# Index broadcasts staged in the last tile's gather rows, with PE and ACT work reordered between tiles

A Trainium2 kernel in raw Bass, reviewed for correctness before it was run.

## The reference

~~~python
import numpy as np
import jax
import jax.numpy as jnp
def _softmax(x, axis=-1):
    return jax.nn.softmax(x, axis=axis)
def _gelu(x):
    return jax.nn.gelu(x, approximate=True)
def _silu(x):
    return jax.nn.silu(x)
def _sigmoid(x):
    return jax.nn.sigmoid(x)
def _layernorm(x, axis=-1, eps=1e-05):
    m = jnp.mean(x, axis=axis, keepdims=True)
    v = jnp.var(x, axis=axis, keepdims=True)
    return (x - m) / jnp.sqrt(v + eps)
def _scatter_add(tgt, idx, src, axis=0):
    return tgt.at[idx].add(src)
def _segment_sum(src, seg, n):
    return jax.ops.segment_sum(src, seg, n)
kernel_name = 'mk_dlrm_tower_d1_rec_r8_9914cb'
def setup_inputs(seed: int=0):
    np.random.seed(seed)
    _w = jnp.asarray
    def _rec_inputs():
        import jax
        import jax.numpy as jnp
        _tk = jax.random.key(seed)
        ids = jnp.stack([jax.random.randint(jax.random.fold_in(_tk, 200 + f), (512,), 0, v, jnp.int32) for f, v in enumerate([1250, 12500, 1250, 1000, 1250, 1250, 125000, 12500, 1250, 1000, 1000, 1250, 1000, 12500, 12500, 12500, 12500, 1250, 12500, 12500, 1250, 1250, 1000, 1250, 1250, 1000])], axis=1)
        tbl_0 = 0.05 * jax.random.normal(jax.random.fold_in(_tk, 500 + 0), (1250, 128), jnp.float32)
        tbl_1 = 0.05 * jax.random.normal(jax.random.fold_in(_tk, 500 + 1), (12500, 128), jnp.float32)
        tbl_2 = 0.05 * jax.random.normal(jax.random.fold_in(_tk, 500 + 2), (1250, 128), jnp.float32)
        tbl_3 = 0.05 * jax.random.normal(jax.random.fold_in(_tk, 500 + 3), (1000, 128), jnp.float32)
        tbl_4 = 0.05 * jax.random.normal(jax.random.fold_in(_tk, 500 + 4), (1250, 128), jnp.float32)
        tbl_5 = 0.05 * jax.random.normal(jax.random.fold_in(_tk, 500 + 5), (1250, 128), jnp.float32)
        tbl_6 = 0.05 * jax.random.normal(jax.random.fold_in(_tk, 500 + 6), (125000, 128), jnp.float32)
        tbl_7 = 0.05 * jax.random.normal(jax.random.fold_in(_tk, 500 + 7), (12500, 128), jnp.float32)
        tbl_8 = 0.05 * jax.random.normal(jax.random.fold_in(_tk, 500 + 8), (1250, 128), jnp.float32)
        tbl_9 = 0.05 * jax.random.normal(jax.random.fold_in(_tk, 500 + 9), (1000, 128), jnp.float32)
        tbl_10 = 0.05 * jax.random.normal(jax.random.fold_in(_tk, 500 + 10), (1000, 128), jnp.float32)
        tbl_11 = 0.05 * jax.random.normal(jax.random.fold_in(_tk, 500 + 11), (1250, 128), jnp.float32)
        tbl_12 = 0.05 * jax.random.normal(jax.random.fold_in(_tk, 500 + 12), (1000, 128), jnp.float32)
        tbl_13 = 0.05 * jax.random.normal(jax.random.fold_in(_tk, 500 + 13), (12500, 128), jnp.float32)
        tbl_14 = 0.05 * jax.random.normal(jax.random.fold_in(_tk, 500 + 14), (12500, 128), jnp.float32)
        tbl_15 = 0.05 * jax.random.normal(jax.random.fold_in(_tk, 500 + 15), (12500, 128), jnp.float32)
        tbl_16 = 0.05 * jax.random.normal(jax.random.fold_in(_tk, 500 + 16), (12500, 128), jnp.float32)
        tbl_17 = 0.05 * jax.random.normal(jax.random.fold_in(_tk, 500 + 17), (1250, 128), jnp.float32)
        tbl_18 = 0.05 * jax.random.normal(jax.random.fold_in(_tk, 500 + 18), (12500, 128), jnp.float32)
        tbl_19 = 0.05 * jax.random.normal(jax.random.fold_in(_tk, 500 + 19), (12500, 128), jnp.float32)
        tbl_20 = 0.05 * jax.random.normal(jax.random.fold_in(_tk, 500 + 20), (1250, 128), jnp.float32)
        tbl_21 = 0.05 * jax.random.normal(jax.random.fold_in(_tk, 500 + 21), (1250, 128), jnp.float32)
        tbl_22 = 0.05 * jax.random.normal(jax.random.fold_in(_tk, 500 + 22), (1000, 128), jnp.float32)
        tbl_23 = 0.05 * jax.random.normal(jax.random.fold_in(_tk, 500 + 23), (1250, 128), jnp.float32)
        tbl_24 = 0.05 * jax.random.normal(jax.random.fold_in(_tk, 500 + 24), (1250, 128), jnp.float32)
        tbl_25 = 0.05 * jax.random.normal(jax.random.fold_in(_tk, 500 + 25), (1000, 128), jnp.float32)
        _rk = jax.random.fold_in(_tk, 7)
        r_dense_x = -0.000514642 + 1.00011 * jax.random.normal(jax.random.fold_in(_rk, 101), (512, 128), jnp.float32)
        W_top1 = 0.0456912 * jax.random.normal(jax.random.fold_in(_tk, 801), (479, 512), jnp.float32)
        W_top2 = 0.0441942 * jax.random.normal(jax.random.fold_in(_tk, 802), (512, 256), jnp.float32)
        W_top3 = 0.0625 * jax.random.normal(jax.random.fold_in(_tk, 803), (256, 1), jnp.float32)
        b_top1 = jnp.zeros((512,), jnp.float32)
        b_top2 = jnp.zeros((256,), jnp.float32)
        return (r_dense_x, ids, tbl_0, tbl_1, tbl_2, tbl_3, tbl_4, tbl_5, tbl_6, tbl_7, tbl_8, tbl_9, tbl_10, tbl_11, tbl_12, tbl_13, tbl_14, tbl_15, tbl_16, tbl_17, tbl_18, tbl_19, tbl_20, tbl_21, tbl_22, tbl_23, tbl_24, tbl_25, W_top1, b_top1, W_top2, b_top2, W_top3)
    r_dense_x, ids, tbl_0, tbl_1, tbl_2, tbl_3, tbl_4, tbl_5, tbl_6, tbl_7, tbl_8, tbl_9, tbl_10, tbl_11, tbl_12, tbl_13, tbl_14, tbl_15, tbl_16, tbl_17, tbl_18, tbl_19, tbl_20, tbl_21, tbl_22, tbl_23, tbl_24, tbl_25, W_top1, b_top1, W_top2, b_top2, W_top3 = _rec_inputs()
    def _L0_rec_setup():
        import jax, jax.numpy as jnp
        import numpy as np
        F = 26
        D = 128
        B = 2048
        _TRIU_I, _TRIU_J = np.triu_indices(F + 1, k=1)
        _TRIU_I = jnp.asarray(_TRIU_I)
        _TRIU_J = jnp.asarray(_TRIU_J)
        key = jax.random.key(seed)
        k1, k2 = jax.random.split(key)
        sparse_x = jax.random.normal(k1, (B, F, D), dtype=jnp.float32)
        dense_x = jax.random.normal(k2, (B, D), dtype=jnp.float32)
        return {'sparse_x': sparse_x, 'dense_x': dense_x}
    _L0_rec_all = _L0_rec_setup()
    _L0_rec_in = {k: v for k, v in _L0_rec_all.items() if k in ()}
    del _L0_rec_all
    return {'r_dense_x': r_dense_x, 'ids': ids, 'tbl_0': tbl_0, 'tbl_1': tbl_1, 'tbl_2': tbl_2, 'tbl_3': tbl_3, 'tbl_4': tbl_4, 'tbl_5': tbl_5, 'tbl_6': tbl_6, 'tbl_7': tbl_7, 'tbl_8': tbl_8, 'tbl_9': tbl_9, 'tbl_10': tbl_10, 'tbl_11': tbl_11, 'tbl_12': tbl_12, 'tbl_13': tbl_13, 'tbl_14': tbl_14, 'tbl_15': tbl_15, 'tbl_16': tbl_16, 'tbl_17': tbl_17, 'tbl_18': tbl_18, 'tbl_19': tbl_19, 'tbl_20': tbl_20, 'tbl_21': tbl_21, 'tbl_22': tbl_22, 'tbl_23': tbl_23, 'tbl_24': tbl_24, 'tbl_25': tbl_25, 'W_top1': W_top1, 'b_top1': b_top1, 'W_top2': W_top2, 'b_top2': b_top2, 'W_top3': W_top3}
def reference(r_dense_x, ids, tbl_0, tbl_1, tbl_2, tbl_3, tbl_4, tbl_5, tbl_6, tbl_7, tbl_8, tbl_9, tbl_10, tbl_11, tbl_12, tbl_13, tbl_14, tbl_15, tbl_16, tbl_17, tbl_18, tbl_19, tbl_20, tbl_21, tbl_22, tbl_23, tbl_24, tbl_25, W_top1, b_top1, W_top2, b_top2, W_top3):
    import jax
    import jax.numpy as jnp
    def _L0_rec_ref(sparse_x, dense_x):
        import jax, jax.numpy as jnp
        import numpy as np
        F = 26
        D = 128
        B = 2048
        _TRIU_I, _TRIU_J = np.triu_indices(F + 1, k=1)
        _TRIU_I = jnp.asarray(_TRIU_I)
        _TRIU_J = jnp.asarray(_TRIU_J)
        combined = jnp.concatenate([sparse_x, dense_x[:, None, :]], axis=1)
        interact = jnp.einsum('bfd,bgd->bfg', combined, combined)
        return interact[:, _TRIU_I, _TRIU_J]
    e = jnp.stack([tbl_0[ids[:, 0]], tbl_1[ids[:, 1]], tbl_2[ids[:, 2]], tbl_3[ids[:, 3]], tbl_4[ids[:, 4]], tbl_5[ids[:, 5]], tbl_6[ids[:, 6]], tbl_7[ids[:, 7]], tbl_8[ids[:, 8]], tbl_9[ids[:, 9]], tbl_10[ids[:, 10]], tbl_11[ids[:, 11]], tbl_12[ids[:, 12]], tbl_13[ids[:, 13]], tbl_14[ids[:, 14]], tbl_15[ids[:, 15]], tbl_16[ids[:, 16]], tbl_17[ids[:, 17]], tbl_18[ids[:, 18]], tbl_19[ids[:, 19]], tbl_20[ids[:, 20]], tbl_21[ids[:, 21]], tbl_22[ids[:, 22]], tbl_23[ids[:, 23]], tbl_24[ids[:, 24]], tbl_25[ids[:, 25]]], axis=1)
    z = _L0_rec_ref(e, r_dense_x)
    z = z.reshape(z.shape[0], -1)
    h = jnp.concatenate([z, r_dense_x], axis=1)
    h = jnp.maximum(h @ W_top1 + b_top1, 0.0)
    h = jnp.maximum(h @ W_top2 + b_top2, 0.0)
    y = h @ W_top3
    return y
_drawn_inputs = setup_inputs
def setup_inputs(seed=0):
    import zlib
    import numpy as np
    out = dict(_drawn_inputs(seed))
    spreads = {'b_top1': (0.0, 0.1), 'b_top2': (0.0, 0.1)}
    factors = {}
    for name, (base, spread) in spreads.items():
        noise = np.random.default_rng([zlib.crc32(name.encode()), seed]).standard_normal(out[name].shape)
        drawn = base * np.exp(spread * noise) if base else spread * noise
        out[name] = jnp.asarray(drawn.astype(out[name].dtype))
    for name, factor in factors.items():
        out[name] = (out[name] * factor).astype(out[name].dtype)
    return out
~~~

## The kernel before

This version passed the check below.

~~~python
from contextlib import ExitStack
import concourse.bass as bass
from concourse import mybir
F32 = mybir.dt.float32
F32R = mybir.dt.float32r
I32 = mybir.dt.int32
ALU = mybir.AluOpType
ACT = mybir.ActivationFunctionType
P = 128
TILES = 4
BATCH = TILES * P
FIELDS = 26
SLOTS = FIELDS + 1
D = 128
VOCAB = [1250, 12500, 1250, 1000, 1250, 1250, 125000, 12500, 1250, 1000, 1000, 1250, 1000,
         12500, 12500, 12500, 12500, 1250, 12500, 12500, 1250, 1250, 1000, 1250, 1250, 1000]
LOOK_FIELDS = [3, 9, 10, 12, 22, 25, 0, 2, 4, 5]
GATHER_FIELDS = [f for f in range(FIELDS) if f not in LOOK_FIELDS]
NL = len(LOOK_FIELDS)
NG = len(GATHER_FIELDS)
DENSE = NL
SLOT_FIELDS = LOOK_FIELDS + [FIELDS] + GATHER_FIELDS
CHUNKS = [-(-VOCAB[f] // P) for f in LOOK_FIELDS]
MAX_CHUNKS = max(CHUNKS)
CHUNK_KINDS = sorted(set(CHUNKS))
COUPLES = NL // 2
STEPS = [CHUNKS[2 * j] for j in range(COUPLES)]
STEP0 = [sum(STEPS[:j]) for j in range(COUPLES + 1)]
RING = 7
ACT_COUPLES = [1, 2, 3]
DVE_STEPS = [STEPS[j] - (j in ACT_COUPLES) for j in range(COUPLES)]
DVE_STEP0 = [sum(DVE_STEPS[:j]) for j in range(COUPLES + 1)]
ACT_STEP0 = [STEP0[j] - DVE_STEP0[j] for j in range(COUPLES + 1)]
WIDE_HELD = 2
FIRST_COPIED = 8
COPY_CHUNKS = 8
HEAD_STEPS = 4
LEAD_STEPS = 3
assert all(CHUNKS[2 * j] == CHUNKS[2 * j + 1] for j in range(COUPLES))
ARENA = 58
PLACE = [0, 8, 16, 24, 32, 40, 48, 0, 10, 20]
FREED_BY = [None] * 7 + [0, 1, 1]
for _i in range(7, NL):
    _last = max(f for f in range(7) if PLACE[f] < PLACE[_i] + CHUNKS[_i] and PLACE[_i] < PLACE[f] + CHUNKS[f])
    assert FREED_BY[_i] == _last // 2
GROUP = 4
NGROUPS = NG // GROUP
H1 = 512
H2 = 256
N1 = H1 // P
N2 = H2 // P
HALF = N1 // 2
JQ = P // 4
QB = JQ // 2
PACKS = [
    (16, 0, [(1, 0, 11), (0, 1, 16)]),
    (8, 0, [(1, 0, 8), (0, 1, 8)]),
    (4, 0, [(8, 8, 3), (1, 0, 4), (0, 1, 4)]),
    (24, 16, [(1, 0, 3), (0, 1, 8)]),
    (2, 0, [(4, 4, 6), (1, 0, 2), (0, 1, 2)]),
    (1, 0, [(2, 2, 13)]),
    (26, 24, [(0, 1, 2)]),
]
PACK_ENDS = [0, 2, 6]
DOTS = [(16, 11, 1), (4, 12, 3), (1, 3, len(PACKS))]
def pack_order():
    order = []
    for g0, f0, dims in PACKS:
        box = [(f0, g0)]
        for step_g, step_f, count in dims:
            box = [(f + n * step_f, g + n * step_g) for f, g in box for n in range(count)]
        order += box
    return order
PAIRS = SLOTS * (SLOTS - 1) // 2
assert sorted(pack_order()) == [(f, g) for f in range(SLOTS) for g in range(f + 1, SLOTS)]
PAIR_CHUNKS = -(-PAIRS // P)
def pack_count(dims):
    n = 1
    for _, _, count in dims:
        n *= count
    return n
for _c, _end in enumerate(PACK_ENDS):
    assert sum(pack_count(dims) for _, _, dims in PACKS[:_end + 1]) >= min(PAIRS, (_c + 1) * P)
def turn_index(t, g):
    return 1 + t * NGROUPS + g
def build(nc, ids_gather, ids_look, x, tables, looks, w1, b1, w2, b2, w3, out):
    with ExitStack() as ctx:
        def sb(name, shape, dt=F32):
            return ctx.enter_context(nc.sbuf_tensor(name, shape, dt))
        def sem(name):
            return ctx.enter_context(nc.semaphore(name))
        ident = sb("ident", [P, P])
        zeros = sb("zeros", [P, P])
        row_ids = sb("row_ids", [P, len(CHUNK_KINDS), MAX_CHUNKS])
        minus_ids = sb("minus_ids", [P, len(CHUNK_KINDS), MAX_CHUNKS])
        ids_rows = sb("ids_rows", [P, TILES * NG], I32)
        ids_wide = sb("ids_wide", [P, WIDE_HELD, 2 * BATCH], I32)
        with nc.sbuf_tensor("table", [P, ARENA, D], F32) as table:
            pass
        low = sb("low", [P, ARENA, D], F32R)
        high = sb("high", [P, ARENA, D], F32R)
        onehot = sb("onehot", [P, RING, 2 * BATCH], F32R)
        rows = sb("rows", [P, TILES * NG, D])
        x_rows = sb("x_rows", [P, TILES, D])
        dense = sb("dense", [P, BATCH])
        vecs = sb("vecs", [P, BATCH // 2, SLOTS, 2])
        dots = sb("dots", [P, SLOTS, 32])
        pairs = sb("pairs", [P, PAIR_CHUNKS * P])
        pairs_t = sb("pairs_t", [P, PAIR_CHUNKS, P])
        w1_sb = sb("w1_sb", [P, PAIR_CHUNKS + 1, H1])
        w2_sb = sb("w2_sb", [P, N1, H2])
        w3_sb = sb("w3_sb", [P, N2])
        b1_sb = sb("b1_sb", [P, N1])
        b2_sb = sb("b2_sb", [P, N2])
        h1 = sb("h1", [P, N1, P])
        h2 = sb("h2", [P, N2, P])
        y = x_rows[0:1, :, :].rearrange("p t d -> p (t d)")
        turn_ps = ctx.enter_context(nc.psum_tensor("turn_ps", [P, 2, 512], F32))
        gram_ps = ctx.enter_context(nc.psum_tensor("gram_ps", [P, 2, 512], F32))
        look_ps = ctx.enter_context(nc.psum_tensor("look_ps", [P, 4, 512], F32))
        ids_landed = sem("ids_landed")
        wide_landed = [sem(f"wide_landed{j}") for j in range(COUPLES)]
        head_landed = [sem(f"head_landed{i}") for i in range(2)]
        high_head = sem("high_head")
        low_head = sem("low_head")
        table_landed = [sem(f"table_landed{i}") for i in range(NL)]
        x_landed, w1_landed, w2_landed, small_landed = sem("x_landed"), sem("w1_landed"), sem("w2_landed"), sem("small_landed")
        rows_landed = [[sem(f"rows_landed{t}_{g}") for g in range(NGROUPS)] for t in range(TILES)]
        blank = sem("blank")
        consts_ready = sem("consts_ready")
        zeros_ready = sem("zeros_ready")
        high_ready = sem("high_ready")
        high_copied = sem("high_copied")
        low_ready = sem("low_ready")
        hot_ready = sem("hot_ready")
        hot_act = sem("hot_act")
        minus_ready = sem("minus_ready")
        apart_ready = sem("apart_ready")
        step_used = sem("step_used")
        look_saved = sem("look_saved")
        last_look_saved = sem("last_look_saved")
        turned = sem("turned")
        turn_saved = sem("turn_saved")
        gram_done = sem("gram_done")
        dots_ready = sem("dots_ready")
        pairs_packed = sem("pairs_packed")
        pairs_turned = sem("pairs_turned")
        pairs_saved = [sem("pairs_saved_act"), sem("pairs_saved_dve")]
        h1_done = sem("h1_done")
        h1_saved = [sem("h1_saved_dve"), sem("h1_saved_act")]
        h2_done = sem("h2_done")
        h2_saved = [sem("h2_saved_dve"), sem("h2_saved_act")]
        y_done = sem("y_done")
        y_saved = sem("y_saved")
        out_landed = sem("out_landed")
        def part(arena, i):
            return arena[:, PLACE[i]:PLACE[i] + CHUNKS[i], :]
        def copied(i):
            return (gram_ps, turn_ps)[i % 2][:].rearrange("p b (k d) -> p (b k) d", d=D)[:, 0:min(CHUNKS[i], COPY_CHUNKS), :]
        def head(arena, i):
            return part(arena, i)[:, 0:HEAD_STEPS, :]
        def rest(arena, i):
            return part(arena, i)[:, HEAD_STEPS:, :]
        def kind(j):
            return CHUNK_KINDS.index(STEPS[j])
        def h1_cols(n):
            return look_ps[:, 2 + n // HALF, (n % HALF) * P:(n % HALF + 1) * P]
        def turned_pairs(c):
            return look_ps[:, 1 - c % 2, (2 + c // 2) * P:(3 + c // 2) * P]
        def tile_vecs(t, slots):
            return vecs[:, t * P // 2:(t + 1) * P // 2, slots, :]
        block = ctx.enter_context(nc.Block())
        @block.sync
        def _(sp):
            def wide_dma(j):
                if j >= WIDE_HELD:
                    sp.wait_ge(hot_ready, DVE_STEP0[j - WIDE_HELD + 1])
                    if j - WIDE_HELD in ACT_COUPLES:
                        sp.wait_ge(hot_act, ACT_STEP0[j - WIDE_HELD + 1])
                sp.dma_start(ids_wide[:, j % WIDE_HELD, :],
                             ids_look[j * 2 * BATCH:(j + 1) * 2 * BATCH].rearrange("(o n) -> o n", o=1)
                             .to_broadcast([P, 2 * BATCH])).then_inc(wide_landed[j], 16)
            def table_dma(i):
                if FREED_BY[i] is not None:
                    sp.wait_ge(step_used, STEP0[FREED_BY[i] + 1])
                sp.dma_start(part(table, i), looks[i].rearrange("(p k) d -> p k d", p=P)
                             ).then_inc(table_landed[i], 16)
            sp.dma_start(ids_rows[:], ids_gather).then_inc(ids_landed, 16)
            wide_dma(0)
            for i in range(2):
                sp.dma_start(head(table, i), looks[i].rearrange("(p k) d -> p k d", p=P)[:, 0:HEAD_STEPS, :]
                             ).then_inc(head_landed[i], 16)
            for i in range(2):
                sp.dma_start(rest(table, i), looks[i].rearrange("(p k) d -> p k d", p=P)[:, HEAD_STEPS:, :]
                             ).then_inc(table_landed[i], 16)
            wide_dma(1)
            table_dma(2)
            table_dma(3)
            sp.dma_start(x_rows[:], x.rearrange("(t p) d -> p t d", p=P)).then_inc(x_landed, 16)
            table_dma(4)
            table_dma(5)
            table_dma(6)
            wide_dma(2)
            table_dma(7)
            wide_dma(3)
            table_dma(8)
            table_dma(9)
            wide_dma(4)
            sp.dma_start(w1_sb[:].rearrange("p c n -> p (c n)"), w1).then_inc(w1_landed, 16)
            sp.dma_start(b1_sb[:], b1).then_inc(small_landed, 16)
            sp.dma_start(b2_sb[:], b2).then_inc(small_landed, 16)
            sp.dma_start(w3_sb[:], w3).then_inc(small_landed, 16)
            sp.dma_start(w2_sb[:], w2.rearrange("(n p) m -> p n m", p=P)).then_inc(w2_landed, 16)
            sp.wait_ge(y_saved, TILES)
            sp.dma_start(out.rearrange("b o -> o b"), y).then_inc(out_landed, 16)
            sp.wait_ge(out_landed, 16)
        @block.gpsimd
        def _(pool):
            for n, chunks in enumerate(CHUNK_KINDS):
                nc.gpsimd.iota(row_ids[:, n, 0:chunks], pattern=[[1, chunks]], base=0, channel_multiplier=chunks,
                               allow_small_or_imprecise_dtypes=True).then_inc(consts_ready, 1)
            nc.gpsimd.memset(ident[:], 0.0).then_inc(blank, 1)
            pool.wait_ge(blank, 1)
            nc.gpsimd.affine_select(out=ident[:], in_=ident[:], compare_op=ALU.not_equal, fill=1.0, base=0,
                                    pattern=[[-1, P]], channel_multiplier=1).then_inc(consts_ready, 1)
            pool.wait_ge(ids_landed, 16)
            for t in range(TILES):
                for i in range(NG):
                    nc.gpsimd.indirect_dma_start(
                        rows[:, t * NG + i, :], None, tables[GATHER_FIELDS[i]],
                        bass.IndirectOffsetOnAxis(ap=ids_rows[:, t * NG + i:t * NG + i + 1], axis=0)
                    ).then_inc(rows_landed[t][i // GROUP], 16)
        @block.tensor
        def _(pe):
            part_of_code = ExitStack()
            def go_on(name):
                part_of_code.close()
                part_of_code.enter_context(nc.body(name, valid_engines=[mybir.EngineType.PE]))
            def hop(name):
                pe.br(f"{name}_pad")
                go_on(f"{name}_back")
            def pad(name):
                pe.br(f"{name}_over")
                go_on(f"{name}_pad")
                pe.wait_ge(zeros_ready, 1)
                pe.br(f"{name}_back")
                go_on(f"{name}_over")
            def look_up(j):
                if j >= 2:
                    pe.wait_ge(look_saved, j - 1)
                head = HEAD_STEPS if j == 0 else LEAD_STEPS
                order = [(f, name, k) for name in ("high", "low") for f in range(2) for k in range(head)]
                if j > 0:
                    order[:2 * head] = [(f, "high", k) for k in range(head) for f in range(2)]
                order += [(f, name, k) for k in range(head, STEPS[j]) for f in range(2) for name in ("high", "low")]
                for f, name, k in order:
                    i = 2 * j + f
                    if f == 0 and name == "high":
                        if k < DVE_STEPS[j]:
                            pe.wait_ge(hot_ready, DVE_STEP0[j] + k + 1)
                        else:
                            pe.wait_ge(hot_act, ACT_STEP0[j + 1])
                    if j == 0 and k == 0:
                        pe.wait_ge(high_head if name == "high" else low_head, i + 1)
                    if k == (HEAD_STEPS if j == 0 else 0):
                        pe.wait_ge(high_ready if name == "high" else low_ready, i + 1)
                    weights = part(high if name == "high" else low, i)[:, k, :]
                    mm = nc.tensor.matmul(look_ps[:, j % 2 * 2 + f, :], weights,
                                          onehot[:, (STEP0[j] + k) % RING, f * BATCH:(f + 1) * BATCH],
                                          start=(name == "high" and k == 0),
                                          stop=(name == "low" and k == STEPS[j] - 1))
                    if f == 1 and name == "low":
                        mm.then_inc(step_used, 1)
                    if j == COUPLES - 1 and f == 1 and name == "low" and k % 2 == 1 and k < 2 * NGROUPS:
                        turn(0, k // 2)
                    if j == COUPLES - 1 and f == 1 and name == "low" and k == STEPS[j] - 2:
                        hop("tile0")
            def turn_x():
                pe.wait_ge(x_landed, 16)
                for i in range(TILES):
                    mm = nc.tensor.transpose(turn_ps[:, 0, i * P:(i + 1) * P], x_rows[:, i, :], ident[:])
                mm.then_inc(turned, 1)
            def turn(t, g):
                n = turn_index(t, g)
                pe.wait_ge(turn_saved, n - 1)
                pe.wait_ge(rows_landed[t][g], 16 * GROUP)
                for i in range(GROUP):
                    mm = nc.tensor.transpose(turn_ps[:, n % 2, i * P:(i + 1) * P],
                                             rows[:, t * NG + g * GROUP + i, :], ident[:])
                mm.then_inc(turned, 1)
            def gram(t, b, pad_at=None):
                if b == 0:
                    pe.wait_ge(turn_saved, turn_index(t, NGROUPS - 1) + 1)
                    if t > 0:
                        pe.wait_ge(dots_ready, t * len(DOTS))
                for q in range(QB):
                    if q == pad_at:
                        pad(f"gram{t}_{b}")
                    for j in range(4):
                        s = t * P + j * JQ + b * QB + q
                        v = vecs[:, s // 2, :, s % 2]
                        mm = nc.tensor.matmul(gram_ps[32 * j:32 * j + SLOTS, b, q * SLOTS:(q + 1) * SLOTS],
                                              v, v, start=True, stop=True)
                if b == 1:
                    mm.then_inc(gram_done, 1)
            def layer1_dense(t, n0=0, n1=N1):
                if t > 0:
                    pe.wait_ge(h1_saved[0], t * HALF)
                    pe.wait_ge(h1_saved[1], t * HALF)
                for n in range(n0, n1):
                    nc.tensor.matmul(h1_cols(n), w1_sb[:, PAIR_CHUNKS, n * P:(n + 1) * P],
                                     dense[:, t * P:(t + 1) * P], start=(n % HALF == 0), stop=False,
                                     skip_group_check=True)
            def turn_pairs(t, c):
                pe.wait_ge(pairs_packed, t * PAIR_CHUNKS + c + 1)
                if c == 1 and t > 0:
                    pe.wait_ge(y_saved, t)
                if c == 2:
                    pe.wait_ge(pairs_saved[0], t * 2 + 1)
                nc.tensor.transpose(turned_pairs(c), pairs[:, c * P:(c + 1) * P], ident[:]).then_inc(pairs_turned, 1)
            def layer1_pairs(t, c, n0=0, n1=N1):
                if c < 2:
                    pe.wait_ge(pairs_saved[0], t * 2 + c + 1)
                else:
                    pe.wait_ge(pairs_saved[1], t + 1)
                for n in range(n0, n1):
                    mm = nc.tensor.matmul(h1_cols(n), w1_sb[:, c, n * P:(n + 1) * P],
                                          pairs_t[:, c, :], start=False, stop=(c == PAIR_CHUNKS - 1),
                                          skip_group_check=True)
                    if c == PAIR_CHUNKS - 1 and n % HALF == HALF - 1:
                        mm.then_inc(h1_done, 1)
            def layer2(t, m):
                for n in range(N1):
                    if m == 0:
                        pe.wait_ge(h1_saved[n // HALF], t * HALF + n % HALF + 1)
                    mm = nc.tensor.matmul(look_ps[:, m, 0:P], w2_sb[:, n, m * P:(m + 1) * P],
                                          h1[:, n, :], start=(n == 0), stop=(n == N1 - 1))
                mm.then_inc(h2_done, 1)
            def layer2_both(t):
                for n in range(N1):
                    pe.wait_ge(h1_saved[n // HALF], t * HALF + n % HALF + 1)
                    for m in range(N2):
                        mm = nc.tensor.matmul(look_ps[:, m, 0:P], w2_sb[:, n, m * P:(m + 1) * P],
                                              h1[:, n, :], start=(n == 0), stop=(n == N1 - 1))
                        if n == N1 - 1:
                            mm.then_inc(h2_done, 1)
            def layer3(t):
                if t > 0:
                    pe.wait_ge(y_saved, t)
                for m in range(N2):
                    pe.wait_ge(h2_saved[m], t + 1)
                    mm = nc.tensor.matmul(look_ps[0:1, 0, P:2 * P], w3_sb[:, m:m + 1], h2[:, m, :],
                                          start=(m == 0), stop=(m == N2 - 1))
                mm.then_inc(y_done, 1)
            def keep_clock(count):
                for _ in range(count):
                    nc.tensor.matmul(look_ps[:, 2, 0:4 * SLOTS], zeros[:], zeros[:, 0:4 * SLOTS],
                                     start=True, stop=True)
            pe.wait_ge(zeros_ready, 1)
            keep_clock(12)
            pe.wait_ge(wide_landed[0], 16)
            keep_clock(3)
            pe.wait_ge(head_landed[0], 16)
            keep_clock(2)
            look_up(0)
            pe.wait_ge(consts_ready, len(CHUNK_KINDS) + 1)
            turn_x()
            for j in range(1, COUPLES):
                look_up(j)
            turn(1, 0)
            pe.wait_ge(look_saved, COUPLES)
            pe.wait_ge(last_look_saved, 1)
            gram(0, 0)
            pad("tile0")
            turn(1, 1)
            hop("pairs0")
            gram(0, 1)
            pe.wait_ge(w1_landed, 16)
            layer1_dense(0)
            pad("pairs0")
            turn(1, 2)
            turn(1, 3)
            turn_pairs(0, 0)
            turn_pairs(0, 1)
            layer1_pairs(0, 0)
            turn_pairs(0, 2)
            layer1_pairs(0, 1)
            layer1_pairs(0, 2)
            gram(1, 0)
            pe.wait_ge(w2_landed, 16)
            layer2(0, 0)
            layer2(0, 1)
            gram(1, 1)
            turn(2, 0)
            layer1_dense(1)
            layer3(0)
            hop("gram2_0")
            turn_pairs(1, 0)
            turn_pairs(1, 1)
            turn(2, 1)
            layer1_pairs(1, 0)
            turn_pairs(1, 2)
            turn(2, 2)
            layer1_pairs(1, 1)
            layer1_pairs(1, 2)
            turn(2, 3)
            pad("gram2_0")
            layer2(1, 0)
            hop("gram2_1")
            gram(2, 0)
            pad("gram2_1")
            layer2(1, 1)
            gram(2, 1)
            layer1_dense(2)
            layer3(1)
            turn(3, 0)
            turn_pairs(2, 0)
            turn_pairs(2, 1)
            layer1_pairs(2, 0)
            turn_pairs(2, 2)
            layer1_pairs(2, 1)
            hop("gram3_0")
            layer1_pairs(2, 2)
            turn(3, 1)
            layer2(2, 0)
            layer2(2, 1)
            turn(3, 2)
            layer3(2)
            hop("gram3_1")
            turn(3, 3)
            gram(3, 0, pad_at=QB // 2)
            gram(3, 1, pad_at=QB // 2)
            layer1_dense(3, 0, N1 - 1)
            turn_pairs(3, 0)
            layer1_dense(3, N1 - 1, N1)
            layer1_pairs(3, 0, 0, HALF)
            turn_pairs(3, 1)
            layer1_pairs(3, 0, HALF, N1)
            turn_pairs(3, 2)
            layer1_pairs(3, 1)
            layer1_pairs(3, 2)
            layer2_both(3)
            layer3(3)
            pe.br("tensor_end")
            part_of_code.close()
            nc.switch_bb("tensor_end")
        @block.vector
        def _(dve):
            copy = nc.vector.tensor_copy
            def subtract(out, a, b):
                return nc.vector.tensor_tensor(out, a, b, ALU.subtract)
            def make_low(i):
                if i < FIRST_COPIED:
                    dve.wait_ge(high_ready, i + 1)
                    subtract(part(low, i), part(table, i), part(high, i).bitcast(F32)).then_inc(low_ready, 1)
                    return
                dve.wait_ge(high_copied, i - FIRST_COPIED + 1)
                n = min(CHUNKS[i], COPY_CHUNKS)
                ins = subtract(part(low, i)[:, 0:n, :], part(table, i)[:, 0:n, :], copied(i))
                if n < CHUNKS[i]:
                    ins = subtract(part(low, i)[:, n:, :], part(table, i)[:, n:, :], part(high, i)[:, n:, :].bitcast(F32))
                ins.then_inc(low_ready, 1)
            def make_hot(j, k):
                if k == 0:
                    dve.wait_ge(wide_landed[j], 16)
                q = STEP0[j] + k
                if q >= RING:
                    dve.wait_ge(step_used, q - RING + 1)
                nc.vector.tensor_scalar(onehot[:, q % RING, :], ids_wide[:, j % WIDE_HELD, :],
                                        row_ids[:, kind(j), k:k + 1], None, ALU.is_equal).then_inc(hot_ready, 1)
            def pack(t):
                dve.wait_ge(gram_done, t + 1)
                done = at = 0
                for piece, (first, count, until) in enumerate(DOTS):
                    products = gram_ps[:, :, 0:QB * SLOTS].rearrange("p h (q g) -> p g h q", g=SLOTS)
                    nc.vector.transpose(dots[:, first:first + count, :], products[:, first:first + count]
                                        ).then_inc(dots_ready, 1)
                    dve.wait_ge(dots_ready, t * len(DOTS) + piece + 1)
                    for m in range(done, until):
                        g, f, dims = PACKS[m]
                        n = pack_count(dims)
                        src = bass.AP(tensor=dots[:].tensor, offset=g * 32 + f,
                                      ap=[[SLOTS * 32, P]] + [[32 * step_g + step_f, count]
                                                              for step_g, step_f, count in dims])
                        names = "abc"[:len(dims)]
                        dst = pairs[:, at:at + n]
                        if len(dims) > 1:
                            dst = dst.rearrange(f"p ({' '.join(names)}) -> p {' '.join(names)}",
                                                **{a: d[2] for a, d in zip(names, dims)})
                        ins = copy(dst, src)
                        if m in PACK_ENDS:
                            ins.then_inc(pairs_packed, 1)
                        at += n
                    done = until
            def save_pairs(t):
                dve.wait_ge(pairs_turned, (t + 1) * PAIR_CHUNKS)
                copy(pairs_t[:, 2, :], turned_pairs(2)).then_inc(pairs_saved[1], 1)
            def save_h1(t):
                dve.wait_ge(h1_done, t * 2 + 1)
                for n in range(HALF):
                    nc.vector.tensor_scalar(h1[:, n, :], h1_cols(n), b1_sb[:, n:n + 1],
                                            0.0, ALU.add, ALU.max).then_inc(h1_saved[0], 1)
            def save_h2(t):
                dve.wait_ge(h2_done, t * 2 + 1)
                nc.vector.tensor_scalar(h2[:, 0, :], look_ps[:, 0, 0:P], b2_sb[:, 0:1], 0.0, ALU.add,
                                        ALU.max).then_inc(h2_saved[0], 1)
            nc.vector.memset(zeros[:], 0.0).then_inc(zeros_ready, 1)
            nc.vector.memset(pairs[:, PAIRS:], 0.0)
            dve.wait_ge(consts_ready, len(CHUNK_KINDS))
            for n, chunks in enumerate(CHUNK_KINDS):
                nc.vector.tensor_scalar(minus_ids[:, n, 0:chunks], row_ids[:, n, 0:chunks], -1.0, None, ALU.mult
                                        ).then_inc(minus_ready, 1)
            for k in range(HEAD_STEPS):
                make_hot(0, k)
            for i in range(2):
                dve.wait_ge(high_head, i + 1)
                subtract(head(low, i), head(table, i), head(high, i).bitcast(F32)).then_inc(low_head, 1)
            make_hot(0, HEAD_STEPS)
            for i in range(2):
                dve.wait_ge(high_ready, i + 1)
                subtract(rest(low, i), rest(table, i), rest(high, i).bitcast(F32)).then_inc(low_ready, 1)
            for k in range(HEAD_STEPS + 1, STEPS[0]):
                make_hot(0, k)
            for j in range(1, COUPLES):
                make_hot(j, 0)
                make_hot(j, 1)
                make_low(2 * j)
                make_hot(j, 2)
                make_low(2 * j + 1)
                for k in range(LEAD_STEPS, DVE_STEPS[j]):
                    make_hot(j, k)
            dve.wait_ge(step_used, STEP0[COUPLES])
            copy(vecs[:, :, NL - 1, :], look_ps[:, (COUPLES - 1) % 2 * 2 + 1, :].rearrange("p (b o) -> p b o", o=2)
                 ).then_inc(last_look_saved, 1)
            dve.wait_ge(small_landed, 48)
            for t in range(TILES):
                pack(t)
                save_pairs(t)
                save_h1(t)
                save_h2(t)
        @block.scalar
        def _(act):
            copy = nc.scalar.copy
            def make_high(i):
                act.wait_ge(table_landed[i], 16)
                copy(part(high, i), part(table, i)).then_inc(high_ready, 1)
            def copy_high(i):
                act.wait_ge(high_ready, i + 1)
                if i - 2 >= FIRST_COPIED:
                    act.wait_ge(low_ready, i - 1)
                if i % 2 == 1:
                    act.wait_ge(turn_saved, 1)
                    act.wait_ge(hot_act, ACT_STEP0[COUPLES])
                n = min(CHUNKS[i], COPY_CHUNKS)
                copy(copied(i), part(high, i)[:, 0:n, :].bitcast(F32)).then_inc(high_copied, 1)
            def make_hot(j):
                k = DVE_STEPS[j]
                q = STEP0[j] + k
                m = ACT_STEP0[j]
                apart = turn_ps[:].rearrange("p b n -> p (b n)")
                if m == 0:
                    act.wait_ge(minus_ready, len(CHUNK_KINDS))
                    act.wait_ge(turn_saved, 1)
                else:
                    act.wait_ge(hot_act, m)
                act.wait_ge(wide_landed[j], 16)
                nc.scalar.activation(apart, ids_wide[:, j % WIDE_HELD, :], ACT.Abs,
                                     bias=minus_ids[:, kind(j), k:k + 1]).then_inc(apart_ready, 1)
                act.wait_ge(apart_ready, m + 1)
                act.wait_ge(step_used, q - RING + 1)
                nc.scalar.activation(onehot[:, q % RING, :], apart, ACT.Relu, bias=1.0, scale=-1.0
                                     ).then_inc(hot_act, 1)
            def save_look(j):
                act.wait_ge(step_used, STEP0[j + 1])
                b = j % 2 * 2
                if j < COUPLES - 1:
                    copy(vecs[:, :, 2 * j:2 * j + 2, :], look_ps[:, b:b + 2, :].rearrange("p f (b o) -> p b f o", o=2)
                         ).then_inc(look_saved, 1)
                else:
                    copy(vecs[:, :, 2 * j, :], look_ps[:, b, :].rearrange("p (b o) -> p b o", o=2)).then_inc(look_saved, 1)
            def save_x():
                act.wait_ge(turned, 1)
                copy(dense[:], turn_ps[:, 0, :])
                copy(vecs[:, :, DENSE, :], turn_ps[:, 0, :].rearrange("p (b o) -> p b o", o=2)).then_inc(turn_saved, 1)
            def save_turn(t, g):
                n = turn_index(t, g)
                s = NL + 1 + g * GROUP
                act.wait_ge(turned, n + 1)
                copy(tile_vecs(t, slice(s, s + GROUP)),
                     turn_ps[:, n % 2, :].rearrange("p (s b o) -> p b s o", s=GROUP, o=2)).then_inc(turn_saved, 1)
            def save_pairs(t):
                for c in range(2):
                    act.wait_ge(pairs_turned, t * PAIR_CHUNKS + c + 1)
                    copy(pairs_t[:, c, :], turned_pairs(c)).then_inc(pairs_saved[0], 1)
            def save_h1(t):
                act.wait_ge(h1_done, t * 2 + 2)
                for n in range(HALF, N1):
                    nc.scalar.activation(h1[:, n, :], h1_cols(n), ACT.Relu,
                                         bias=b1_sb[:, n:n + 1]).then_inc(h1_saved[1], 1)
            def save_h2(t):
                act.wait_ge(h2_done, t * 2 + 2)
                nc.scalar.activation(h2[:, 1, :], look_ps[:, 1, 0:P], ACT.Relu,
                                     bias=b2_sb[:, 1:2]).then_inc(h2_saved[1], 1)
            def save_y(t):
                act.wait_ge(y_done, t + 1)
                copy(y[:, t * P:(t + 1) * P], look_ps[0:1, 0, P:2 * P]).then_inc(y_saved, 1)
            act.wait_ge(zeros_ready, 1)
            nc.scalar.activation(h1[0:1, 0, :], zeros[0:1, :], ACT.Relu)
            for i in range(2):
                act.wait_ge(head_landed[i], 16)
                copy(head(high, i), head(table, i)).then_inc(high_head, 1)
            for i in range(2):
                act.wait_ge(table_landed[i], 16)
                copy(rest(high, i), rest(table, i)).then_inc(high_ready, 1)
            make_high(2)
            make_high(3)
            save_look(0)
            save_x()
            make_high(4)
            make_hot(1)
            make_high(5)
            save_look(1)
            make_high(6)
            make_hot(2)
            make_high(7)
            save_look(2)
            make_high(8)
            copy_high(8)
            make_hot(3)
            make_high(9)
            copy_high(9)
            save_look(3)
            save_turn(0, 0)
            save_turn(0, 1)
            save_turn(0, 2)
            save_turn(0, 3)
            save_look(4)
            save_turn(1, 0)
            act.wait_ge(small_landed, 48)
            save_turn(1, 1)
            save_turn(1, 2)
            save_turn(1, 3)
            save_pairs(0)
            save_h1(0)
            save_h2(0)
            save_turn(2, 0)
            save_y(0)
            save_pairs(1)
            save_turn(2, 1)
            save_turn(2, 2)
            save_h1(1)
            save_turn(2, 3)
            save_h2(1)
            save_y(1)
            save_turn(3, 0)
            save_pairs(2)
            save_h1(2)
            save_turn(3, 1)
            save_h2(2)
            save_turn(3, 2)
            save_y(2)
            save_turn(3, 3)
            save_pairs(3)
            save_h1(3)
            save_h2(3)
            save_y(3)
def kernel(**inputs):
    import numpy as np
    import concourse.bacc as bacc
    from concourse.bass_utils import run_bass_kernel_spmd
    row_of = {}
    for i in range(SLOTS):
        for j in range(i + 1, SLOTS):
            row_of[i, j] = len(row_of)
    order = [row_of[tuple(sorted((SLOT_FIELDS[f], SLOT_FIELDS[g])))] for f, g in pack_order()]
    w1_in = np.asarray(inputs["W_top1"])
    w1 = np.zeros(((PAIR_CHUNKS + 1) * P, H1), w1_in.dtype)
    w1[:PAIRS] = w1_in[np.array(order)]
    w1[PAIR_CHUNKS * P:] = w1_in[PAIRS:]
    ids = np.asarray(inputs["ids"])
    arrays = {
        "ids_gather": ids[:, GATHER_FIELDS].reshape(TILES, P, NG).transpose(1, 0, 2).reshape(P, -1),
        "ids_look": ids[:, LOOK_FIELDS].T.reshape(-1),
        "x": inputs["r_dense_x"],
        "w1": w1.reshape(PAIR_CHUNKS + 1, P, H1).transpose(1, 0, 2).reshape(P, -1),
        "b1": np.asarray(inputs["b_top1"]).reshape(N1, P).T,
        "w2": inputs["W_top2"],
        "b2": np.asarray(inputs["b_top2"]).reshape(N2, P).T,
        "w3": np.asarray(inputs["W_top3"]).reshape(N2, P).T,
    }
    for i, f in enumerate(LOOK_FIELDS):
        rows = np.asarray(inputs[f"tbl_{f}"])
        padded = np.zeros((CHUNKS[i] * P, D), rows.dtype)
        padded[:VOCAB[f]] = rows
        arrays[f"tbl_{f}"] = padded
    for f in GATHER_FIELDS:
        arrays[f"tbl_{f}"] = inputs[f"tbl_{f}"]
    nc = bacc.Bacc("TRN2", target_bir_lowering=False, num_devices=1)
    given, dram = {}, {}
    for name, a in arrays.items():
        given[f"{name}_dram"] = np.ascontiguousarray(a)
        dram[name] = nc.dram_tensor(f"{name}_dram", given[f"{name}_dram"].shape,
                                    mybir.dt.from_np(given[f"{name}_dram"].dtype), kind="ExternalInput").ap()
    out = nc.dram_tensor("out_dram", (BATCH, 1), F32, kind="ExternalOutput").ap()
    build(nc, dram["ids_gather"], dram["ids_look"], dram["x"], {f: dram[f"tbl_{f}"] for f in GATHER_FIELDS},
          [dram[f"tbl_{f}"] for f in LOOK_FIELDS], dram["w1"], dram["b1"], dram["w2"], dram["b2"], dram["w3"], out)
    result = run_bass_kernel_spmd(nc, [given], core_ids=[0])
    return result.results[0]["out_dram"]
~~~

## The change

The broadcast index vectors for couples 2 and 3 get their own storage in the part of `rows` that belongs to batch tile 3. Their DMAs can then start early, without waiting for `ids_wide` to come free, while the gathers of tile 3 wait until the one-hot builders have read them. The tensor and scalar streams are also reordered: turns of tile 1 move earlier, `turn_pairs(2, 0)` runs ahead of `layer3(1)`, and `save_pairs` is split by chunk so that ACT can interleave it with other evacuations. One instruction-stream pad moves to after `gram(3, 1)`.

~~~diff
--- before.py
+++ after.py
@@ -30,9 +30,10 @@
 ACT_COUPLES = [1, 2, 3]
 DVE_STEPS = [STEPS[j] - (j in ACT_COUPLES) for j in range(COUPLES)]
 DVE_STEP0 = [sum(DVE_STEPS[:j]) for j in range(COUPLES + 1)]
 ACT_STEP0 = [STEP0[j] - DVE_STEP0[j] for j in range(COUPLES + 1)]
-WIDE_HELD = 2
+WIDE_PLACE = [0, 1, 2, 3, 0]
+WIDE_OWN = 2
 FIRST_COPIED = 8
 COPY_CHUNKS = 8
 HEAD_STEPS = 4
 LEAD_STEPS = 3
@@ -93,9 +94,9 @@
         zeros = sb("zeros", [P, P])
         row_ids = sb("row_ids", [P, len(CHUNK_KINDS), MAX_CHUNKS])
         minus_ids = sb("minus_ids", [P, len(CHUNK_KINDS), MAX_CHUNKS])
         ids_rows = sb("ids_rows", [P, TILES * NG], I32)
-        ids_wide = sb("ids_wide", [P, WIDE_HELD, 2 * BATCH], I32)
+        ids_wide = sb("ids_wide", [P, WIDE_OWN, 2 * BATCH], I32)
         with nc.sbuf_tensor("table", [P, ARENA, D], F32) as table:
             pass
         low = sb("low", [P, ARENA, D], F32R)
         high = sb("high", [P, ARENA, D], F32R)
@@ -160,8 +161,14 @@
         def head(arena, i):
             return part(arena, i)[:, 0:HEAD_STEPS, :]
         def rest(arena, i):
             return part(arena, i)[:, HEAD_STEPS:, :]
+        def wide(j):
+            place = WIDE_PLACE[j]
+            if place < WIDE_OWN:
+                return ids_wide[:, place, :]
+            first = (TILES - 1) * NG + (place - WIDE_OWN) * (2 * BATCH // D)
+            return rows[:, first:first + 2 * BATCH // D, :].rearrange("p n d -> p (n d)").bitcast(I32)
         def kind(j):
             return CHUNK_KINDS.index(STEPS[j])
         def h1_cols(n):
             return look_ps[:, 2 + n // HALF, (n % HALF) * P:(n % HALF + 1) * P]
@@ -172,13 +179,11 @@
         block = ctx.enter_context(nc.Block())
         @block.sync
         def _(sp):
             def wide_dma(j):
-                if j >= WIDE_HELD:
-                    sp.wait_ge(hot_ready, DVE_STEP0[j - WIDE_HELD + 1])
-                    if j - WIDE_HELD in ACT_COUPLES:
-                        sp.wait_ge(hot_act, ACT_STEP0[j - WIDE_HELD + 1])
-                sp.dma_start(ids_wide[:, j % WIDE_HELD, :],
+                if j == COUPLES - 1:
+                    sp.wait_ge(hot_ready, DVE_STEP0[1])
+                sp.dma_start(wide(j),
                              ids_look[j * 2 * BATCH:(j + 1) * 2 * BATCH].rearrange("(o n) -> o n", o=1)
                              .to_broadcast([P, 2 * BATCH])).then_inc(wide_landed[j], 16)
             def table_dma(i):
                 if FREED_BY[i] is not None:
@@ -197,13 +202,13 @@
             table_dma(2)
             table_dma(3)
             sp.dma_start(x_rows[:], x.rearrange("(t p) d -> p t d", p=P)).then_inc(x_landed, 16)
             table_dma(4)
+            wide_dma(2)
             table_dma(5)
             table_dma(6)
-            wide_dma(2)
+            wide_dma(3)
             table_dma(7)
-            wide_dma(3)
             table_dma(8)
             table_dma(9)
             wide_dma(4)
             sp.dma_start(w1_sb[:].rearrange("p c n -> p (c n)"), w1).then_inc(w1_landed, 16)
@@ -224,8 +229,11 @@
             nc.gpsimd.affine_select(out=ident[:], in_=ident[:], compare_op=ALU.not_equal, fill=1.0, base=0,
                                     pattern=[[-1, P]], channel_multiplier=1).then_inc(consts_ready, 1)
             pool.wait_ge(ids_landed, 16)
             for t in range(TILES):
+                if t == TILES - 1:
+                    pool.wait_ge(hot_ready, DVE_STEP0[4])
+                    pool.wait_ge(hot_act, ACT_STEP0[4])
                 for i in range(NG):
                     nc.gpsimd.indirect_dma_start(
                         rows[:, t * NG + i, :], None, tables[GATHER_FIELDS[i]],
                         bass.IndirectOffsetOnAxis(ap=ids_rows[:, t * NG + i:t * NG + i + 1], axis=0)
@@ -367,21 +375,21 @@
             turn_x()
             for j in range(1, COUPLES):
                 look_up(j)
             turn(1, 0)
+            turn(1, 1)
             pe.wait_ge(look_saved, COUPLES)
             pe.wait_ge(last_look_saved, 1)
             gram(0, 0)
             pad("tile0")
-            turn(1, 1)
+            turn(1, 2)
             hop("pairs0")
             gram(0, 1)
             pe.wait_ge(w1_landed, 16)
             layer1_dense(0)
             pad("pairs0")
-            turn(1, 2)
+            turn_pairs(0, 0)
             turn(1, 3)
-            turn_pairs(0, 0)
             turn_pairs(0, 1)
             layer1_pairs(0, 0)
             turn_pairs(0, 2)
             layer1_pairs(0, 1)
@@ -411,13 +419,13 @@
             pad("gram2_1")
             layer2(1, 1)
             gram(2, 1)
             layer1_dense(2)
+            turn_pairs(2, 0)
             layer3(1)
-            turn(3, 0)
-            turn_pairs(2, 0)
             turn_pairs(2, 1)
             layer1_pairs(2, 0)
+            turn(3, 0)
             turn_pairs(2, 2)
             layer1_pairs(2, 1)
             hop("gram3_0")
             layer1_pairs(2, 2)
@@ -428,9 +436,10 @@
             layer3(2)
             hop("gram3_1")
             turn(3, 3)
             gram(3, 0, pad_at=QB // 2)
-            gram(3, 1, pad_at=QB // 2)
+            gram(3, 1)
+            pad("gram3_1")
             layer1_dense(3, 0, N1 - 1)
             turn_pairs(3, 0)
             layer1_dense(3, N1 - 1, N1)
             layer1_pairs(3, 0, 0, HALF)
@@ -465,9 +474,9 @@
                     dve.wait_ge(wide_landed[j], 16)
                 q = STEP0[j] + k
                 if q >= RING:
                     dve.wait_ge(step_used, q - RING + 1)
-                nc.vector.tensor_scalar(onehot[:, q % RING, :], ids_wide[:, j % WIDE_HELD, :],
+                nc.vector.tensor_scalar(onehot[:, q % RING, :], wide(j),
                                         row_ids[:, kind(j), k:k + 1], None, ALU.is_equal).then_inc(hot_ready, 1)
             def pack(t):
                 dve.wait_ge(gram_done, t + 1)
                 done = at = 0
@@ -563,9 +572,9 @@
                     act.wait_ge(turn_saved, 1)
                 else:
                     act.wait_ge(hot_act, m)
                 act.wait_ge(wide_landed[j], 16)
-                nc.scalar.activation(apart, ids_wide[:, j % WIDE_HELD, :], ACT.Abs,
+                nc.scalar.activation(apart, wide(j), ACT.Abs,
                                      bias=minus_ids[:, kind(j), k:k + 1]).then_inc(apart_ready, 1)
                 act.wait_ge(apart_ready, m + 1)
                 act.wait_ge(step_used, q - RING + 1)
                 nc.scalar.activation(onehot[:, q % RING, :], apart, ACT.Relu, bias=1.0, scale=-1.0
@@ -587,12 +596,11 @@
                 s = NL + 1 + g * GROUP
                 act.wait_ge(turned, n + 1)
                 copy(tile_vecs(t, slice(s, s + GROUP)),
                      turn_ps[:, n % 2, :].rearrange("p (s b o) -> p b s o", s=GROUP, o=2)).then_inc(turn_saved, 1)
-            def save_pairs(t):
-                for c in range(2):
-                    act.wait_ge(pairs_turned, t * PAIR_CHUNKS + c + 1)
-                    copy(pairs_t[:, c, :], turned_pairs(c)).then_inc(pairs_saved[0], 1)
+            def save_pairs(t, c):
+                act.wait_ge(pairs_turned, t * PAIR_CHUNKS + c + 1)
+                copy(pairs_t[:, c, :], turned_pairs(c)).then_inc(pairs_saved[0], 1)
             def save_h1(t):
                 act.wait_ge(h1_done, t * 2 + 2)
                 for n in range(HALF, N1):
                     nc.scalar.activation(h1[:, n, :], h1_cols(n), ACT.Relu,
@@ -638,30 +646,34 @@
             save_turn(1, 0)
             act.wait_ge(small_landed, 48)
             save_turn(1, 1)
             save_turn(1, 2)
+            save_pairs(0, 0)
             save_turn(1, 3)
-            save_pairs(0)
+            save_pairs(0, 1)
             save_h1(0)
             save_h2(0)
             save_turn(2, 0)
             save_y(0)
-            save_pairs(1)
+            save_pairs(1, 0)
+            save_pairs(1, 1)
             save_turn(2, 1)
             save_turn(2, 2)
             save_h1(1)
             save_turn(2, 3)
             save_h2(1)
+            save_pairs(2, 0)
             save_y(1)
+            save_pairs(2, 1)
             save_turn(3, 0)
-            save_pairs(2)
             save_h1(2)
             save_turn(3, 1)
             save_h2(2)
             save_turn(3, 2)
             save_y(2)
             save_turn(3, 3)
-            save_pairs(3)
+            save_pairs(3, 0)
+            save_pairs(3, 1)
             save_h1(3)
             save_h2(3)
             save_y(3)
 def kernel(**inputs):
~~~

## The check

The check is the build for the chip, then a run in the instruction-level simulator with its race detector on. The run must end, and the outputs must be finite and agree with the reference within bounds. The ways it can end:

A. it passes
B. a data race: two accesses to the same memory (SBUF, PSUM or DRAM) that nothing orders, a PSUM bank conflict among them
C. a semaphore race: a wait that different increments can meet, or an increment or clear that is not ordered with a wait and can change what the wait sees
D. deadlock or hang: instructions wait on each other for ever, whether the build finds the cycle, the simulator stops, or the run times out
E. NaN or inf turns up in an output or on the way
F. wrong values: finite, but they differ from the reference by more than the check allows
G. a read of memory that was never written or still holds another tile's data, or an access out of bounds
H. the build refuses the kernel: no space, an operand or instruction that the hardware rules do not allow, or a check of the builder such as low-precision accumulation
I. the chip stops the program with an error

## The review, before the run

**Index storage in `rows`.** `wide(2)` covers row slots 48–55 and `wide(3)` covers 56–63. Each is 8×128 = 1024 words, so they fit exactly in tile 3's 16 slots.
- Writers are the SP DMA first, then tile 3's gathers. Readers are DVE `make_hot` and the ACT `Abs`.
- The pool waits for `hot_ready` ≥ `DVE_STEP0[4]` = 8+7+7+9 = 31 and `hot_act` ≥ 3. That covers every DVE step of couples 0–3 and all three ACT builders.
- Each ACT `Relu` waits for its `Abs` through `apart_ready`, so `hot_act` covers the `Abs` read.
- The two DMA writes to the same bytes are ordered through `wide_landed[j]`, `hot_ready` and the pool wait. Safe.

**`wide_dma(4)`.** It reuses place 0, which only couple 0 reads. `hot_ready` ≥ 8 covers all of couple 0, which ACT never touches. Safe.

**Deadlock.**
- The pool's new wait counts steps of couples 0–3 only. With ACT's stream order (`make_hot(3)` stands behind `save_x` and `make_high(8)`), these need `wide_dma(0..3)`, which no longer wait, `x`, and tables 0–8. Table 7 waits for 8 steps and table 8 for 16.
- Turns inside the last lookup need tile 0 rows, gathered before the pool wait. No cycle.

**Turn banks.** `turn` waits for `turn_saved` ≥ n−1.
- `turn(1,1)` is n=6 and needs 5, met by `save_turn(0,3)` before `save_look(4)`.
- `turn(1,2)` needs 6, `turn(1,3)` needs 7, and `turn(3,0)` needs 12. The new ACT order meets each one.

**Split `save_pairs`.** ACT runs (2,0), `save_y(1)`, (2,1). PE runs `turn_pairs(2,0)`, `layer3(1)`, then `turn_pairs(2,1)` waiting for `y_saved` ≥ 2. Counts and order match. `pairs_t` reuse is ordered by PE program order and `pairs_turned`.

**Branches.** Every `hop` still has one `pad`. `gram3_1` is now padded explicitly after `gram(3, 1)`.

**Shapes, dtypes and numerics.** The F32-to-I32 bitcast keeps width, the merged axes are contiguous, and the arithmetic is unchanged. SBUF use is unchanged.

**`look_ps` banks: the place that deserves least trust.** `turned_pairs(0)` is bank 1, columns 256–383. `save_h2(t)` on ACT reads `look_ps[:, 1, 0:P]`, the same bank and all four quadrants.
- In the old order, `layer3(1)` waited for `h2_saved[1]` ≥ 2 before PE reached `turn_pairs(2, 0)`. That ordered ACT's read before PE's write.
- Now `turn_pairs(2, 0)` comes first. Its only wait is `pairs_packed` ≥ 7.
- That count comes from DVE's `pack(2)`, which waits for `gram_done` ≥ 3. DVE waits for nothing from ACT in this stretch.
- PE's last knowledge of ACT is `turn_saved` ≥ 13 (`save_turn(2,3)`) at `gram(2,0)`, and `h1_saved[1]` ≥ 4 (`save_h1(1)`) at `layer1_dense(2)`. Both precede `save_h2(1)` in ACT's program.
- ACT's `save_h2(1)` waits for `h2_done` ≥ 4 from `layer2(1,1)`, so it can start at any time after that.

So a PE write and an ACT read of one PSUM bank have no ordering path. The columns are disjoint, but the Trainium skill's PSUM page makes bank × quadrant the unit of collision, whatever the columns.

The rest of the kernel guards whole banks. The `y_saved` wait for `c == 1` and the `pairs_saved[0]` wait for `c == 2` protect disjoint columns. The `c == 0` case has no wait of its own and relied on `layer3`.

In likely timing, 64 gram matmuls and part of `pack(2)` separate the two accesses. A checker that needs actual overlap would let this pass. One that asks for an ordering per bank would report it. Tiles 1 and 3 keep `layer3(t-1)` before `turn_pairs(t, 0)`, and tile 0 has the `last_look_saved` wait.

The cure is a wait on `h2_saved[1]` ≥ t before `turn_pairs(t, 0)`.

A 0.32, B 0.61, C 0.01, D 0.02, E 0.005, F 0.01, G 0.01, H 0.01, I 0.005.

Forecast: B.

## The result

The version failed with a data race.

~~~text
PsumBankConflict: PSUM bank conflict (core 0): PE WRITE(look_ps) and the earlier Activation READ(look_ps) both use PSUM bank 5, partitions 0-31, and nothing orders them: the earlier instruction is Activation instruction #51 and engine PE is only synchronized with Activation instructions through #50. Two engines may not access one 2048-byte PSUM bank within the same 32-partition quadrant at the same time, reads included and whether or not their bytes overlap (here partitions 0-127 on Activation and 0-127 on PE): the bank is one single-ported RAM per partition and the hardware does not arbitrate. On trn2 the NEFF runs to completion and NRT reports TRAINIUM_NC_ERROR_TYPE_PSUM_COLLISION (NRT_EXEC_COMPLETED_WITH_ERR, code 1004), a colliding read can return corrupted data and a colliding Activation or DVE write is mostly dropped; measured for every pairing of a PE write, an Activation read or write and a DVE read or write in one block, clean across quadrants and across banks. Order the two with a semaphore wait, or put them on different banks. (neuron-cc's scheduler fences such pairs, in a pass concourse does not run; Tile serializes the accesses to each PSUM bank.)
Prior Instruction I-1699 : ACT Activation wait:S[h2_done]>=4 out=[dt.float32@h2_set+128:[[256, 128], [1, 128]]] in=[dt.float32@look_ps_set+512:[[2048, 128], [1, 128]], dt.float32@b2_sb_set+1:[[2, 128], [1, 1]], 1, 0] func=ActivationFunctionType.Relu  update:S[h2_saved_act]++1
Current Instruction I-1133 :  PE Matmult wait:S[pairs_packed]>=7 out=[dt.float32@look_ps_set+768:[[2048, 128], [1, 128]]] in=[dt.float32@ident_set:[[128, 128], [1, 128]], dt.float32@pairs_set:[[384, 128], [1, 128]]] start_tensor_calc=True stop_tensor_calc=True is_transpose=True tile_size=(128, 128) tile_position=(0, 0)  update:S[pairs_turned]++1
~~~

## The repair

A later version passed the same check. Against the failing version:

~~~diff
--- before.py
+++ after.py
@@ -321,6 +321,8 @@
                                      skip_group_check=True)
             def turn_pairs(t, c):
                 pe.wait_ge(pairs_packed, t * PAIR_CHUNKS + c + 1)
+                if c == 0 and t > 0:
+                    pe.wait_ge(h2_saved[1], t)
                 if c == 1 and t > 0:
                     pe.wait_ge(y_saved, t)
                 if c == 2:
@@ -422,9 +424,9 @@
             layer1_dense(2)
             turn_pairs(2, 0)
             layer3(1)
+            turn(3, 0)
             turn_pairs(2, 1)
             layer1_pairs(2, 0)
-            turn(3, 0)
             turn_pairs(2, 2)
             layer1_pairs(2, 1)
             hop("gram3_0")
@@ -663,8 +665,8 @@
             save_h2(1)
             save_pairs(2, 0)
             save_y(1)
+            save_turn(3, 0)
             save_pairs(2, 1)
-            save_turn(3, 0)
             save_h1(2)
             save_turn(3, 1)
             save_h2(2)
~~~

## Which parts matter

Each of these was run through the same check:

- only the part of the repair at lines 324 to 324 (from `if c == 1 and t > 0:`) of the failing version: passed the check
- only the part of the repair at lines 425 to 427 (from `turn_pairs(2, 1)`) of the failing version: failed with a data race, as before
- only the part of the repair at lines 666 to 667 (from `save_pairs(2, 1)`) of the failing version: failed with a data race, as before

## Why

**The fault.** In the PE stream the change moves one call ahead of another:

    turn_pairs(2, 0)
    layer3(1)

The chunk-0 target is `look_ps[:, 1 - c % 2, (2 + c // 2) * P:(3 + c // 2) * P]` with c = 0, that is `look_ps[:, 1, 256:384]`. ACT's `save_h2(t)` reads `look_ps[:, 1, 0:P]`. These are different columns of one 2 KiB bank, over all 128 partitions. `turn_ps` and `gram_ps` take two banks each before `look_ps`, so slice 1 is PSUM bank 5 if the tensors are placed in order, and the tool names that bank.

**Matching the message.**
- The read waits for `S[h2_done]>=4`. `save_h2(t)` waits for t·2+2, so t = 1.
- The write waits for `S[pairs_packed]>=7`. `turn_pairs(t, c)` waits for 3t+c+1, so t = 2 and c = 0.
- The offsets agree. The read is at `look_ps_set+512`, which is bank slice 1, column 0. The write is at `look_ps_set+768`, which is column 256.

**Why nothing orders them.**
- `layer2(1, 1)` raises `h2_done` to 4, and ACT may start `save_h2(1)` at any time after that.
- PE goes on through `gram(2, 1)` and `layer1_dense(2)` to `turn_pairs(2, 0)`, whose only wait is on `pairs_packed`. DVE supplies that count after `gram_done`, and DVE waits for no ACT semaphore on the way.
- The latest ACT work PE has waited for is `turn_saved` ≥ 13, from `save_turn(2,3)`, at `gram(2, 0)`. In ACT's program that call stands directly before `save_h2(1)`.
- This fits "only synchronized with Activation instructions through #50" against a read that is #51.

Before the change, `layer3(1)` stood ahead of `turn_pairs(2, 0)`. Its loop wait `pe.wait_ge(h2_saved[m], t + 1)`, at m = 1, required `h2_saved[1]` ≥ 2. The wait was there for the data in `h2`, but it also fenced bank 5. The reorder dropped the fence without putting another in its place.

**The repair.** These lines remove the fault:

    if c == 0 and t > 0:
        pe.wait_ge(h2_saved[1], t)

At t = 2, PE waits until `save_h2(1)` has completed its read. The producer, `layer2(1, 1)`, is earlier in PE's own stream, so the wait adds no cycle. At t = 1 and t = 3 the call still follows `layer3(t-1)`, so the wait is already met there. For t = 0 it is skipped, and `last_look_saved` covers the last earlier read of that bank, which is DVE's.

Run alone, this part passed. It is a real ordering edge from the end of the read to the write, so it cures the conflict and does not merely hide it.

The other two parts move `turn(3, 0)` on PE and `save_turn(3, 0)` on ACT. Each, run alone, failed with a data race as before. Both leave `turn_pairs(2, 0)` ahead of `layer3(1)` without a wait on `h2_saved[1]`, so they only change the schedule.

Because the first part alone passed, the index storage in `rows`, the pool's new waits, the moved pad and the split `save_pairs` are not part of the failure.

**Not settled.** The message shows a missing order. It does not show whether the two accesses overlapped in time. Putting `turn_pairs(2, 0)` back behind `layer3(1)`, with the rest of the change kept, should also restore the order (not run).

## On a chip

It could do harm: the Trainium skill's PSUM page says a PE write and a ScalarE read in one bank × quadrant at the same time raise `PSUM_COLLISION` (status 1004), even on disjoint columns, and the colliding read mostly returns wrong data, which here would enter `h2` for tile 1. Whether the two accesses would meet in time is not shown; `gram(2, 1)`, `layer1_dense(2)` and part of DVE's `pack(2)` lie between the start of the read's window and the write.

## The review in hindsight

The forecast was right, and it named the exact pair: `save_h2(1)` reading bank 1 of `look_ps` against `turn_pairs(2, 0)` writing it. The deciding step was to ask what PE last knew of ACT, and to answer with counts: `turn_saved` ≥ 13 and `h1_saved[1]` ≥ 4, both before `save_h2(1)` in ACT's program. The tool reports the same gap, with #50 known and #51 not.

Comparing `c == 0`, which had no wait of its own, with the guards on `c == 1` and `c == 2` pointed to the same place. The proposed cure, a wait on `h2_saved[1]` ≥ t, is the part of the repair that passed alone.

The remaining doubt was whether the checker needs real overlap. The message answers it: the complaint is that "nothing orders them".

## What to carry to other kernels

When a call is moved ahead of another in one engine's stream, list every semaphore wait inside the call it passes, and ask which other buffers or banks that wait was also protecting. For PSUM, do this by bank and 32-partition quadrant, not by column, and count reads as well as writes. Then find the last instruction of the other engine that the moved one is known to follow; if the earlier access to the bank comes after it in that engine's program, a wait is missing.
